# A change to a kernel

A Trainium2 kernel in raw Bass. Each change is traced through the code before it is run; then its result is given, and at the end why.

## The inputs

The reference program's inputs, by name, type and shape:

~~~text
x: float32 [32, 32, 256]
cond_2048: float32 [32, 256]
L0_cond_W_ih: float32 [256, 768]
L0_cond_W_hh: float32 [256, 768]
L0_cond_b_ih: float32 [768]
L0_cond_b_hh: float32 [768]
L0_ffn_w_router: float32 [256, 128]
L0_ffn_w_gate: float32 [256, 1024]
L0_ffn_w_up: float32 [256, 1024]
L0_ffn_w_down: float32 [128, 256]
L0_ffn_amplitudes: float32 [128, 8, 2]
L0_ffn_expert_scale: float32 [128]
L0_ffn_shared_w_gate: float32 [256, 256]
L0_ffn_shared_w_up: float32 [256, 256]
L0_ffn_shared_w_down: float32 [256, 256]
~~~

## The kernel

This version passes the check below. Parts that the changes do not touch are left out, as marked.

~~~python
from contextlib import ExitStack
import concourse.bass as bass
from concourse import mybir
F32 = mybir.dt.float32
F32R = mybir.dt.float32r
BF16 = mybir.dt.bfloat16
ALU = mybir.AluOpType
ACT = mybir.ActivationFunctionType
B, T, D = 32, 32, 256
P = 128
Q = 32
NJ = P // Q
FJ = D // NJ
KB = D // P
TC = P // B
NC = T // TC
E, K, I = 128, 8, 128
TOPK, EPS = 4, 1e-8
UW = 256
NU = K * I // UW + 1
ROUTER = 2 * UW * NU
WCOLS = ROUTER + E
RING = 2
NB = 3
LOWEST, HIGHEST = -3.0e38, 3.0e38
EARLY = 2
HN, R, Z, IN = 0, FJ, 2 * FJ, 3 * FJ
def build(nc, x, cond, w_ih, w_hh, b_ih, b_hh, w_router, w_gate, w_up, w_down, amplitudes, expert_scale,
          sw_gate, sw_up, sw_down, out):
    with ExitStack() as ctx:
        def sb(name, shape, dt=F32):
            return ctx.enter_context(nc.sbuf_tensor(name, shape, dt))
        def bank(name):
            return ctx.enter_context(nc.psum_tensor(name, [P, 512], F32))
        def sem(name):
            return ctx.enter_context(nc.semaphore(name))
        whh = sb("whh", [P, KB, 3 * D])
# ... lines 38 to 45 left out
        bh4 = sb("bh4", [NJ, 3, FJ])
        bsum = sb("bsum", [NJ, 3, 4 * FJ])
# ... lines 48 to 52 left out
        ident_r = sb("ident_r", [P, P], F32R)
# ... lines 54 to 62 left out
        xj = sb("xj", [P, T, FJ])
        xT = sb("xT", [P, T, FJ])
        xtok = sb("xtok", [P, NC, D])
        h0 = sb("h0", [P, FJ])
# ... lines 67 to 70 left out
        gi = sb("gi", [P, RING, TC, 2, 4 * FJ], F32R)
# ... lines 72 to 78 left out
        pre = sb("pre", [P, FJ])
# ... lines 80 to 106 left out
        gates = [bank("gates0"), bank("gates1")]
# ... lines 108 to 112 left out
        LOGITS, EMT, COEF = slice(0, E), slice(E, 2 * E), slice(2 * E, 2 * E + K)
        ld_bias = sem("ld_bias")
        ld_wih = sem("ld_wih")
        ld_whh = sem("ld_whh")
        ld_h0 = sem("ld_h0")
        ld_x0 = sem("ld_x0")
        ld_x1 = sem("ld_x1")
        ld_xtok = sem("ld_xtok")
        ld_mix = sem("ld_mix")
        ld_unit = [sem(f"ld_unit{u}") for u in range(NU)]
        ld_router = sem("ld_router")
# ... lines 124 to 127 left out
        xhi_ready = sem("xhi_ready")
        xlo_ready = sem("xlo_ready")
        gi_psum = sem("gi_psum")
        gi_copied = sem("gi_copied")
        gi_hi = sem("gi_hi")
        gi_lo = sem("gi_lo")
        gi_loaded = [sem(f"gi_loaded{n}") for n in range(RING)]
        omz_ready = sem("omz_ready")
        lx_ready = sem("lx_ready")
        tail_mix = sem("tail_mix")
        whh_scaled = sem("whh_scaled")
        bias_step = sem("bias_step")
        mix_step = sem("mix_step")
        x_turned = sem("x_turned")
# ... lines 142 to 146 left out
        pre_ready = sem("pre_ready")
# ... lines 148 to 168 left out
        dlo_ready = sem("dlo_ready")
        down_ready = sem("down_ready")
        out_ready = sem("out_ready")
        stored = [sem("stored0"), sem("stored1")]
        TOPK_STEPS = 7
        SPLITS = NU + 2
        block = ctx.enter_context(nc.Block())
        def rows(w, s):
            return w.rearrange("(j s c) n -> s j c n", j=NJ, s=KB)[s]
        def gi_slot(n):
            return [(0, 2 * n - 2), (0, 2 * n - 2)] if n <= EARLY else [(n - EARLY, 0), (n - EARLY, 1)]
        def gi_due(c, k):
            return [(n, a) for n in range(1, NC) for a in range(2) if gi_slot(n)[a] == (c, k)]
        def xprep_slot(n):
            return (0, 1) if n == 2 else (n - EARLY - 1, 3)
        def after(c, k):
            return (c, k - 1) if k else (c - 1, TC - 1)
        def unit_order(p):
            return list(range(NU)) if p < NC - 1 else [NU - 1] + list(range(NU - 1))
        @block.sync
        def _(sp):
            for j in range(NJ):
                sp.dma_start(xj[Q * j:Q * (j + 1), 0:2 * TC, :], x[:, 0:2 * TC, FJ * j:FJ * (j + 1)])\
                    .then_inc(ld_x0, 16)
            for s in range(KB):
                sp.dma_start(wih[:, s, :], rows(w_ih, s)).then_inc(ld_wih, 16)
            for s in range(KB):
                sp.dma_start(whh[:, s, 0:D], rows(w_hh, s)[:, :, 2 * D:3 * D]).then_inc(ld_whh, 16)
                sp.dma_start(whh[:, s, D:3 * D], rows(w_hh, s)[:, :, 0:2 * D]).then_inc(ld_whh, 16)
            for j in range(NJ):
                sp.dma_start(xj[Q * j:Q * (j + 1), 2 * TC:T, :], x[:, 2 * TC:T, FJ * j:FJ * (j + 1)])\
                    .then_inc(ld_x1, 16)
            for s in range(KB):
                sp.dma_start(wraw[:, s, ROUTER:WCOLS], rows(w_router, s)).then_inc(ld_router, 16)
            for u in range(NU):
                g, up, at = (w_gate, w_up, UW * u) if u < NU - 1 else (sw_gate, sw_up, 0)
                c0 = 2 * UW * u
                for s in range(KB):
                    sp.dma_start(wraw[:, s, c0:c0 + UW], rows(g, s)[:, :, at:at + UW]).then_inc(ld_unit[u], 16)
                    sp.dma_start(wraw[:, s, c0 + UW:c0 + 2 * UW], rows(up, s)[:, :, at:at + UW])\
                        .then_inc(ld_unit[u], 16)
            sp.dma_start(draw[:, 0, :], w_down).then_inc(ld_down, 16)
            sp.dma_start(draw[:, 1:3, :], sw_down.rearrange("(s p) n -> p s n", p=P)).then_inc(ld_down, 16)
            for t in range(TC):
                sp.dma_start(xtok[Q * t:Q * (t + 1), :, :],
                             x.rearrange("b (c t) d -> t b c d", t=TC)[t]).then_inc(ld_xtok, 16)
            def relayout(n):
                sp.wait_ge(gi_lo, 2 * n)
                if n > RING:
                    sp.wait_ge(gates_ready, TC * (n - RING + 1))
                for j in range(NJ):
                    sp.dma_start(gi[Q * j:Q * (j + 1), (n - 1) % RING].bitcast(F32)
                                 .rearrange("b t a n -> b t (a n)"),
                                 gi_halves[:, n % 2, j].bitcast(F32).rearrange("p a n -> p (a n)"))\
                        .then_inc(gi_loaded[(n - 1) % RING], 16)
            def store(p):
                sp.wait_ge(out_ready, p + 1)
                for t in range(TC):
                    sp.dma_start(out[:, TC * p + t, :], ot[Q * t:Q * (t + 1), p % 2, :])\
                        .then_inc(stored[p % 2], 16)
            for n in range(1, RING + 2):
                relayout(n)
            for p in range(NC):
                if RING + 2 + p < NC:
                    relayout(RING + 2 + p)
                store(p)
            for parity in range(2):
                sp.wait_ge(stored[parity], 16 * TC * (NC // 2))
        @block.gpsimd
        def _(pool):
# ... lines 239 to 254 left out
            def halves(t):
                c, k = t // TC, t % TC
                pool.wait_ge(hT_ready, t + 2)
                if k == 0 and c >= 2:
                    pool.wait_ge(unit_ready, NU * (c - 1))
                pool.tensor_copy(hThi[:, c % 2, :, k, :], hT[:, c % 2, :, k, :]).then_inc(hThi_ready, 1)
                pool.wait_ge(hThi_ready, t + 1)
                pool.tensor_tensor(hTlo[:, c % 2, :, k, :], hT[:, c % 2, :, k, :],
                                   hThi[:, c % 2, :, k, :].bitcast(F32), ALU.subtract).then_inc(hTlo_ready, 1)
            def mix_basis(p):
                pool.wait_ge(coef_ready, p + 1)
                pool.wait_ge(q_ready, NU * p + NU - 1)
                pool.tensor_tensor(qc[:, :].rearrange("p (k i) -> p k i", k=K),
                                   q[:, p % 2, :].rearrange("p (k i) -> p k i", k=K),
                                   coef[:, p % 2, :].rearrange("p (k o) -> p k o", o=1).to_broadcast([P, K, I]),
                                   ALU.mult).then_inc(pool_mix, 1)
                pool.wait_ge(pool_mix, 4 * p + 1)
                pool.tensor_tensor(half[:, :], qc[:, 0:4 * I], qc[:, 4 * I:8 * I], ALU.add).then_inc(pool_mix, 1)
                pool.wait_ge(pool_mix, 4 * p + 2)
                pool.tensor_tensor(quarter[:, :], half[:, 0:2 * I], half[:, 2 * I:4 * I], ALU.add)\
                    .then_inc(pool_mix, 1)
                pool.wait_ge(pool_mix, 4 * p + 3)
                if p >= 1:
                    pool.wait_ge(turned_ready, p)
                pool.tensor_tensor(mixed[:, :], quarter[:, 0:I], quarter[:, I:2 * I], ALU.add)\
                    .then_inc(pool_mix, 1)
            def lo_x(n):
                pool.wait_ge(xhi_ready, n)
                pool.tensor_tensor(x_lo[:, n % 2].rearrange("p s b t -> p t s b"),
                                   xT[:, TC * n:TC * (n + 1), :].rearrange("p t (s b) -> p t s b", s=KB),
                                   x_hi[:, n % 2].bitcast(F32).rearrange("p s b t -> p t s b"),
                                   ALU.subtract).then_inc(xlo_ready, 1)
            def lo_gi(n, a):
                pool.wait_ge(gi_hi, 2 * (n - 1) + a + 1)
                pool.tensor_tensor(gi_halves[:, n % 2, 2 * a:2 * a + 2, 1, :], gi_raw[:, 2 * a:2 * a + 2, :],
                                   gi_halves[:, n % 2, 2 * a:2 * a + 2, 0, :].bitcast(F32),
                                   ALU.subtract).then_inc(gi_lo, 1)
            pool.wait_ge(wih_split, 1)
            pool.tensor_tensor(wih_lo[:, 1, :], wih[:, 1, :], wih_hi[:, 1, :].bitcast(F32), ALU.subtract)\
                .then_inc(wih_split, 1)
            lo_x(1)
            for c in range(NC):
                for k in range(TC):
                    halves(TC * c + k)
                    for n, a in gi_due(*after(c, k)):
                        lo_gi(n, a)
                    for n in range(2, NC):
                        if xprep_slot(n) == (c, k):
                            lo_x(n)
                    if k == 0 and c >= 2:
                        mix_basis(c - 2)
            mix_basis(NC - 2)
        @block.scalar
        def _(act):
            for name, dst in ((b_ih, bi4), (b_hh, bh4)):
                act.dma_start(dst[:, :, :], name.rearrange("(g j c) -> j g c", g=3, j=NJ)).then_inc(ld_bias, 16)
            for j in range(NJ):
                act.dma_start(h0[Q * j:Q * (j + 1), :], cond[:, FJ * j:FJ * (j + 1)]).then_inc(ld_h0, 16)
            act.wait_ge(const_ready, 14)
            act.activation(ident_r[:, :], ident[:, :], ACT.Copy).then_inc(ident_ready, 1)
            act.wait_ge(ld_wih, 16 * KB)
            act.activation(wih_hi[:, :, :], wih[:, :, :], ACT.Copy).then_inc(wih_split, 1)
            def hi_x(n):
                act.wait_ge(x_turned, 1 if n == 1 else 2)
                if n >= 3:
                    act.wait_ge(gi_psum, 2 * (n - 2))
                act.activation(x_hi[:, n % 2].rearrange("p s b t -> p t s b"),
                               xT[:, TC * n:TC * (n + 1), :].rearrange("p t (s b) -> p t s b", s=KB),
                               ACT.Copy).then_inc(xhi_ready, 1)
            hi_x(1)
            act.wait_ge(ld_whh, 16 * 2 * KB)
            act.activation(whh[:, :, 0:D], whh[:, :, 0:D], ACT.Copy, scale=0.5).then_inc(whh_scaled, 1)
            act.dma_start(amp[:, :, :], amplitudes).then_inc(ld_mix, 16)
            act.dma_start(scale_e[:, :], expert_scale.rearrange("(e o) -> e o", o=1)).then_inc(ld_mix, 16)
            def evacuate_gi(n, a):
                i = 2 * (n - 1) + a
                act.wait_ge(gi_psum, i + 1)
                if i >= 2:
                    act.wait_ge(gi_lo, i - 1)
                act.activation(gi_raw[:, 2 * a:2 * a + 2, :],
                               gi_bank[a][:, :].rearrange("p (j n) -> p j n", j=2), ACT.Copy).then_inc(gi_copied, 1)
                act.wait_ge(gi_copied, i + 1)
                if n >= 3 and a == 0:
                    act.wait_ge(gi_loaded[(n - 3) % RING], 16 * NJ * ((n - 3) // RING + 1))
                act.activation(gi_halves[:, n % 2, 2 * a:2 * a + 2, 0, :], gi_raw[:, 2 * a:2 * a + 2, :],
                               ACT.Copy).then_inc(gi_hi, 1)
            def tanh_rz(t):
                act.wait_ge(gates_ready, t + 1)
                act.activation(trz[:, :], gates[t % 2][:, R:R + 2 * FJ], ACT.Tanh, scale=0.5).then_inc(rz_ready, 1)
                act.wait_ge(rz_ready, t + 1)
                act.activation(sc_mul[:, :, 1], trz[:, FJ:2 * FJ], ACT.Copy, bias=0.5, scale=-0.5)\
                    .then_inc(omz_ready, 1)
            def tanh_n(t):
                act.wait_ge(pre_ready, t + 1)
                act.activation(sc_add[:, :, 0], pre[:, :], ACT.Tanh).then_inc(n_ready, 1)
            def hi_router():
                act.wait_ge(ld_router, 16 * KB)
                act.activation(whi[:, :, ROUTER:WCOLS], wraw[:, :, ROUTER:WCOLS], ACT.Copy).then_inc(w_hi, 1)
            def hi_unit(u):
                act.wait_ge(ld_unit[u], 16 * 2 * KB)
                cols = slice(2 * UW * u, 2 * UW * (u + 1))
                act.activation(whi[:, :, cols], wraw[:, :, cols], ACT.Copy).then_inc(w_hi, 1)
            def hi_down():
                act.wait_ge(ld_down, 32)
                act.activation(dhi_w[:, :, :], draw[:, :, :], ACT.Copy).then_inc(w_hi, 1)
            def tanh_gate(n):
                act.wait_ge(unit_ready, n + 1)
                if n >= 2:
                    act.wait_ge(p1_ready, n - 1)
                act.activation(th[:, n % 2, :], unit_bank[n % NB][:, 0:UW], ACT.Tanh, scale=0.5)\
                    .then_inc(th_ready, 1)
            def copy_logits(p):
                act.wait_ge(logits_ready, p + 1)
                act.activation(lx[:, 0:E], route[:, LOGITS], ACT.Copy).then_inc(lx_ready, 1)
            def softmax_exp(p):
                act.wait_ge(topk_step, TOPK_STEPS * p + 3)
                act.activation(ex[:, :], lx[:, 0:E], ACT.Exp, bias=negmax[:, :], accum_out=exsum[:, :])\
                    .then_inc(ex_ready, 1)
            def copy_emT(p):
                act.wait_ge(emT_turned, p + 1)
                act.activation(emT[:, :], route[:, EMT], ACT.Copy).then_inc(emT_ready, 1)
            def hi_turned(p):
                act.wait_ge(turned_ready, p + 1)
                if p >= 1:
                    act.wait_ge(down_ready, p)
                act.activation(dhi[:, :, :], turned[:, 0:3 * P].rearrange("p (a b) -> p a b", a=3), ACT.Copy)\
                    .then_inc(dhi_ready, 1)
            def slot(c, k):
                p = c - 1
                if c == 0:
                    if k == 1:
                        hi_router()
                        hi_unit(0)
                    if k == 2:
                        hi_unit(1)
                        hi_unit(2)
                    if k == 3:
                        hi_unit(3)
                        hi_unit(4)
                elif k == 0:
                    copy_logits(p)
                    if p >= 1:
                        tanh_gate(NU * p - 1)
                    softmax_exp(p)
                    if p == 0:
                        hi_down()
                elif k == 1:
                    tanh_gate(NU * p)
                elif k == 2:
# ... lines 404 to 407 left out
                elif k == 3:
                    tanh_gate(NU * p + 2)
                    tanh_gate(NU * p + 3)
                for n, a in gi_due(*after(c, k)):
                    evacuate_gi(n, a)
                for n in range(2, NC):
                    if xprep_slot(n) == (c, k):
                        hi_x(n)
            for c in range(NC):
                for k in range(TC):
                    t = TC * c + k
# ... lines 419 to 433 left out
        def _(pe):
            def x_part(t):
                g = gates[t % 2]
                for j in range(NJ):
                    pe.matmul(g[Q * j:Q * (j + 1), 0:4 * FJ], pick[0:2 * Q + NJ, j, :], bias3[0:2 * Q + NJ, :],
                              start=True, stop=False, skip_group_check=True)
                for s in range(KB):
                    for j in range(NJ):
                        pe.matmul(g[Q * j:Q * (j + 1), R:4 * FJ], xT[:, t, B * s:B * (s + 1)],
                                  wih[:, s, :].rearrange("p (g j c) -> p j g c", g=3, j=NJ)[:, j],
                                  start=False, stop=False, skip_group_check=True)
            def gi_part(n, a):
                dst = gi_bank[a]
                i = 2 * (n - 1) + a
                if i >= 2:
                    pe.wait_ge(gi_copied, i - 1)
                if n == 1 and a == 0:
                    pe.wait_ge(wih_split, 3)
                if a == 0:
                    pe.wait_ge(xlo_ready, n)
                if n - EARLY >= 3:
                    if a == 0:
                        pe.wait_ge(dlo_ready, n - EARLY - 2)
                    else:
                        pe.wait_ge(out_ready, n - EARLY - 2)
                for j in range(2):
                    pe.matmul(dst[:, 4 * FJ * j:4 * FJ * (j + 1)], pick_tok[0:2 * Q + NJ, 2 * a + j, :],
                              bias3[0:2 * Q + NJ, :], start=(j == 0), stop=False, skip_group_check=True)
                for s in range(KB):
                    for st, w in ((x_hi, wih_hi), (x_hi, wih_lo), (x_lo, wih_hi)):
                        last = pe.matmul(dst[:, :].rearrange("p (j n) -> p j n", j=2)[:, :, R:4 * FJ],
                                         st[:, n % 2, s, :, :].rearrange("p b t -> p (b t)"),
                                         w[:, s, :].rearrange("p (g j c) -> p j g c", g=3, j=NJ)[:, 2 * a:2 * a + 2],
                                         start=False, stop=False, skip_group_check=True)
                last.then_inc(gi_psum, 1)
            def inject(t):
                n = t // TC
                if t % TC == 0:
                    pe.wait_ge(gi_loaded[(n - 1) % RING], 16 * NJ * ((n - 1) // RING + 1))
                for a in range(2):
                    pe.matmul(gates[t % 2][:, 0:4 * FJ], ident_r[:, :], gi[:, (n - 1) % RING, t % TC, a, :],
                              start=(a == 0), stop=False, skip_group_check=True)
            def h_part(t):
                pe.wait_ge(hT_ready, t + 1)
                g = gates[t % 2]
                for s in range(KB):
                    for j in range(NJ):
                        st = hT0[:, B * s:B * (s + 1)] if t == 0 else hT[:, (t - 1) // TC % 2, s, (t - 1) % TC, :]
                        last = pe.matmul(g[Q * j:Q * (j + 1), HN:HN + 3 * FJ], st,
                                         whh[:, s, :].rearrange("p (g j c) -> p j g c", g=3, j=NJ)[:, j],
                                         start=False, stop=(s == KB - 1), skip_group_check=True)
                last.then_inc(gates_ready, 1)
            def three(dst, p, cols, blocks):
                for s in blocks:
                    for n, (st, w) in enumerate(((hThi, whi), (hThi, wlo), (hTlo, whi))):
                        last = pe.matmul(dst, st[:, p % 2, s, :, :].rearrange("p t b -> p (t b)"), w[:, s, cols],
                                         start=(s == 0 and n == 0), stop=(s == KB - 1 and n == 2))
                return last
            def logits(p):
                pe.wait_ge(hTlo_ready, TC * (p + 1))
                if p == 0:
                    pe.wait_ge(w_lo, 1)
                else:
                    pe.wait_ge(coef_ready, p)
                three(route[:, LOGITS], p, slice(ROUTER, WCOLS), range(KB)).then_inc(logits_ready, 1)
            def unit(n, blocks):
                p = n // NU
                u = unit_order(p)[n % NU]
                if p == 0:
                    pe.wait_ge(w_lo, u + 2)
                if n >= NB and 0 in blocks:
                    pe.wait_ge(q_ready, n - NB + 1)
                last = three(unit_bank[n % NB][:, :], p, slice(2 * UW * u, 2 * UW * (u + 1)), blocks)
                if KB - 1 in blocks:
                    last.then_inc(unit_ready, 1)
            def turn_em(p):
                pe.wait_ge(topk_step, TOPK_STEPS * p + 5)
                pe.transpose(route[:, EMT], em[:, :], ident[:, :]).then_inc(emT_turned, 1)
            def coefficients(p):
                if p == 0:
                    pe.wait_ge(mix_step, 6)
                pe.wait_ge(emT_ready, p + 1)
                pe.matmul(route[:, COEF], emT[:, :], mix[:, :], start=True, stop=True).then_inc(coef_psum, 1)
            def turn_hidden(p):
                pe.wait_ge(q_ready, NU * (p + 1))
                if p < NC - 1:
                    pe.wait_ge(pool_mix, 4 * (p + 1))
                else:
                    pe.wait_ge(tail_mix, K + 1)
                n = p + 2 + EARLY
                if n < NC:
                    pe.wait_ge(gi_copied, 2 * (n - 1) + 1)
                pe.transpose(turned[:, 0:P], mixed[:, :], ident[:, :])
                pe.transpose(turned[:, P:2 * P], shared[:, p % 2, 0:P], ident[:, :])
                pe.transpose(turned[:, 2 * P:3 * P], shared[:, p % 2, P:2 * P], ident[:, :]).then_inc(turned_ready, 1)
            def project(p):
                n = p + 2 + EARLY
                if n < NC:
                    pe.wait_ge(gi_copied, 2 * n)
                if p == 0:
                    pe.wait_ge(w_lo, SPLITS)
                pe.wait_ge(dlo_ready, p + 1)
                if p >= 1:
                    pe.wait_ge(out_ready, p)
                for a in range(3):
                    for n, (st, w) in enumerate(((dhi, dhi_w), (dhi, dlo_w), (dlo, dhi_w))):
                        last = pe.matmul(down[:, 0:D], st[:, a, :], w[:, a, :],
                                         start=(a == 0 and n == 0), stop=(a == 2 and n == 2))
                last.then_inc(down_ready, 1)
# ... lines 543 to 564 left out
            pe.wait_ge(const_ready, 14)
            pe.wait_ge(bias_step, 11)
            pe.wait_ge(x_turned, 1)
            pe.wait_ge(ld_wih, 16 * KB)
            x_part(0)
            pe.wait_ge(ident_ready, 1)
            pe.wait_ge(whh_scaled, 1)
            for c in range(NC):
                for k in range(TC):
                    t = TC * c + k
                    h_part(t)
                    if t + 1 < TC:
                        x_part(t + 1)
                    elif t + 1 < T:
                        inject(t + 1)
# ... lines 580 to 594 left out
        def _(dve):
            dve.wait_ge(ld_bias, 32)
            dve.wait_ge(const_ready, 6)
            dve.tensor_scalar(bsum[:, 0, HN:HN + FJ], bh4[:, 2, :], 0.5, None, ALU.mult).then_inc(bias_step, 1)
            dve.tensor_tensor(bsum[:, 0, R:R + 2 * FJ].rearrange("j (g c) -> j g c", g=2), bi4[:, 0:2, :], bh4[:, 0:2, :],
                              ALU.add).then_inc(bias_step, 1)
            dve.tensor_copy(bsum[:, 0, IN:IN + FJ], bi4[:, 2, :]).then_inc(bias_step, 1)
            dve.wait_ge(bias_step, 3)
            for a in range(3):
                dve.tensor_copy(bpart[:, a, :], bsum[:, a, :]).then_inc(bias_step, 1)
                dve.wait_ge(bias_step, 4 + 3 * a)
                dve.tensor_copy(bias3[Q * a:Q * a + NJ, :], bpart[:, a, :]).then_inc(bias_step, 1)
                if a < 2:
                    dve.tensor_tensor(bsum[:, a + 1, :], bsum[:, a, :], bpart[:, a, :], ALU.subtract)\
                        .then_inc(bias_step, 1)
                    dve.wait_ge(bias_step, 6 + 3 * a)
            dve.wait_ge(ld_x0, 16 * NJ)
            dve.transpose(xT[:, 0:2 * TC, :].rearrange("p t f -> p (t f)"),
                          xj[:, 0:2 * TC, :].rearrange("p t f -> p (t f)")).then_inc(x_turned, 1)
            dve.wait_ge(ld_h0, 16 * NJ)
            dve.transpose(hT0[:, :], h0[:, :]).then_inc(hT_ready, 1)
            dve.tensor_scalar(hhalf[:, :], h0[:, :], 0.5, None, ALU.mult).then_inc(hhalf_ready, 1)
            dve.wait_ge(wih_split, 1)
            dve.tensor_tensor(wih_lo[:, 0, :], wih[:, 0, :], wih_hi[:, 0, :].bitcast(F32), ALU.subtract)\
                .then_inc(wih_split, 1)
            def gru_step(t):
                c, k = t // TC, t % TC
                g = gates[t % 2]
                dve.wait_ge(rz_ready, t + 1)
                dve.scalar_tensor_tensor(out=m[:, :], in0=trz[:, 0:FJ], scalar=1.0, in1=g[:, HN:HN + FJ],
                                         op0=ALU.add, op1=ALU.mult).then_inc(m_ready, 1)
                dve.wait_ge(m_ready, t + 1)
                dve.tensor_tensor(pre[:, :], m[:, :], g[:, IN:IN + FJ], ALU.add).then_inc(pre_ready, 1)
                dve.wait_ge(hhalf_ready, t + 1)
                dve.scalar_tensor_tensor(out=sc_add[:, :, 1], in0=trz[:, FJ:2 * FJ], scalar=1.0, in1=hhalf[:, :],
                                         op0=ALU.add, op1=ALU.mult).then_inc(blend_ready, 1)
                dve.wait_ge(blend_ready, t + 1)
                dve.wait_ge(n_ready, t + 1)
                dve.tensor_tensor_scan(sc_out[:, :, :].rearrange("p f a -> p (f a)"),
                                       sc_mul[:, :, :].rearrange("p f a -> p (f a)"),
                                       sc_add[:, :, :].rearrange("p f a -> p (f a)"),
                                       0.0, ALU.mult, ALU.add).then_inc(h_ready, 1)
                dve.wait_ge(h_ready, t + 1)
                if k == 0 and c >= 2:
                    dve.wait_ge(hTlo_ready, TC * (c - 1))
                dve.transpose(hT[:, c % 2, :, k, :], sc_out[:, :, 1]).then_inc(hT_ready, 1)
                dve.tensor_scalar(hhalf[:, :], sc_out[:, :, 1], 0.5, None, ALU.mult).then_inc(hhalf_ready, 1)
            def lo_router():
                dve.wait_ge(w_hi, 1)
                dve.tensor_tensor(wlo[:, :, ROUTER:WCOLS], wraw[:, :, ROUTER:WCOLS],
                                  whi[:, :, ROUTER:WCOLS].bitcast(F32), ALU.subtract).then_inc(w_lo, 1)
            def lo_unit(u):
                dve.wait_ge(w_hi, u + 2)
                cols = slice(2 * UW * u, 2 * UW * (u + 1))
                dve.tensor_tensor(wlo[:, :, cols], wraw[:, :, cols], whi[:, :, cols].bitcast(F32), ALU.subtract)\
                    .then_inc(w_lo, 1)
            def lo_down():
                dve.wait_ge(w_hi, SPLITS)
                dve.tensor_tensor(dlo_w[:, :, :], draw[:, :, :], dhi_w[:, :, :].bitcast(F32), ALU.subtract)\
                    .then_inc(w_lo, 1)
            def mixing_table():
                dve.wait_ge(ld_mix, 32)
                dve.tensor_tensor(amp2[:, :, :], amp[:, :, :], amp[:, :, :], ALU.mult).then_inc(mix_step, 1)
                dve.wait_ge(mix_step, 1)
                dve.tensor_tensor(pk[:, :], amp2[:, :, 0], amp2[:, :, 1], ALU.add).then_inc(mix_step, 1)
                dve.wait_ge(mix_step, 2)
                dve.tensor_reduce(psum_k[:, :], pk[:, :], mybir.AxisListType.X, ALU.add).then_inc(mix_step, 1)
                dve.wait_ge(mix_step, 3)
                dve.tensor_scalar(prec[:, :], psum_k[:, :], EPS, None, ALU.add).then_inc(mix_step, 1)
                dve.wait_ge(mix_step, 4)
                dve.reciprocal(prec[:, :], prec[:, :]).then_inc(mix_step, 1)
                dve.wait_ge(mix_step, 5)
                dve.tensor_scalar(mix[:, :], pk[:, :], prec[:, :], scale_e[:, :], ALU.mult, ALU.mult)\
                    .then_inc(mix_step, 1)
            def gated_p1(n):
                dve.wait_ge(th_ready, n + 1)
                if n >= 2:
                    dve.wait_ge(q_ready, n - 1)
                dve.scalar_tensor_tensor(out=p1[:, n % 2, :], in0=th[:, n % 2, :], scalar=1.0,
                                         in1=unit_bank[n % NB][:, 0:UW], op0=ALU.add, op1=ALU.mult)\
                    .then_inc(p1_ready, 1)
            def gated_q(n):
                p = n // NU
                u = unit_order(p)[n % NU]
                dve.wait_ge(p1_ready, n + 1)
                if n % NU == 0 and p >= 2:
                    dve.wait_ge(pool_mix, 4 * (p - 2) + 1)
                dst = q[:, p % 2, UW * u:UW * (u + 1)] if u < NU - 1 else shared[:, p % 2, :]
                dve.scalar_tensor_tensor(out=dst, in0=p1[:, n % 2, :], scalar=0.5, in1=unit_bank[n % NB][:, UW:2 * UW],
                                         op0=ALU.mult, op1=ALU.mult).then_inc(q_ready, 1)
            def topk_max(p):
                dve.wait_ge(lx_ready, p + 1)
                dve.max(v8[:, :], lx[:, 0:E]).then_inc(topk_step, 1)
            def topk_keys(p):
                dve.wait_ge(topk_step, TOPK_STEPS * p + 1)
                dve.tensor_scalar(negmax[:, :], v8[:, 0:1], -1.0, None, ALU.mult).then_inc(topk_step, 1)
                dve.tensor_copy(keys[:, 0:TOPK], v8[:, 0:TOPK]).then_inc(topk_step, 1)
            def topk_mark(p):
                dve.wait_ge(topk_step, TOPK_STEPS * p + 3)
                dve.match_replace(out=marked[:, :], in_to_replace=keys[:, :], in_values=lx[:, :],
                                  imm_value=HIGHEST).then_inc(topk_step, 1)
            def topk_em(p):
                dve.wait_ge(topk_step, TOPK_STEPS * p + 4)
                dve.wait_ge(ex_ready, p + 1)
                dve.scalar_tensor_tensor(out=em[:, :], in0=marked[:, 0:E], scalar=HIGHEST, in1=ex[:, :],
                                         op0=ALU.is_equal, op1=ALU.mult, accum_out=sum4[:, :]).then_inc(topk_step, 1)
            def topk_den(p):
                dve.wait_ge(topk_step, TOPK_STEPS * p + 5)
                dve.scalar_tensor_tensor(out=den[:, :], in0=exsum[:, :], scalar=EPS, in1=sum4[:, :],
                                         op0=ALU.mult, op1=ALU.add).then_inc(topk_step, 1)
            def topk_rec(p):
                dve.wait_ge(topk_step, TOPK_STEPS * p + 6)
                dve.reciprocal(rec[:, :], den[:, :]).then_inc(topk_step, 1)
            def mix_pair(u):
                p = NC - 1
                dve.wait_ge(q_ready, NU * p + u + 2)
                for k in (2 * u, 2 * u + 1):
                    qk, ck = q[:, p % 2, I * k:I * (k + 1)], coef[:, p % 2, k:k + 1]
                    if k == 0:
                        dve.wait_ge(coef_ready, NC)
                        dve.wait_ge(turned_ready, NC - 1)
                        dve.memset(mixed[:, :], 0.0).then_inc(tail_mix, 1)
                    dve.wait_ge(tail_mix, k + 1)
                    dve.scalar_tensor_tensor(out=mixed[:, :], in0=qk, scalar=ck, in1=mixed[:, :],
                                             op0=ALU.mult, op1=ALU.add).then_inc(tail_mix, 1)
            def scale_coefficients(p):
                dve.wait_ge(topk_step, TOPK_STEPS * (p + 1))
                dve.wait_ge(coef_psum, p + 1)
                dve.tensor_scalar(coef[:, p % 2, :], route[:, COEF], rec[:, :], None, ALU.mult)\
                    .then_inc(coef_ready, 1)
            def lo_turned(p):
                dve.wait_ge(dhi_ready, p + 1)
                dve.tensor_tensor(dlo[:, :, :], turned[:, 0:3 * P].rearrange("p (a b) -> p a b", a=3),
                                  dhi[:, :, :].bitcast(F32), ALU.subtract).then_inc(dlo_ready, 1)
            def residual(p):
                dve.wait_ge(down_ready, p + 1)
                if p == 0:
                    dve.wait_ge(ld_xtok, 16 * TC)
                if p >= 2:
                    dve.wait_ge(stored[p % 2], 16 * TC * (p // 2))
                dve.tensor_tensor(ot[:, p % 2, :], down[:, 0:D], xtok[:, p, :], ALU.add).then_inc(out_ready, 1)
            def slot(c, k):
                p = c - 1
                if c == 0:
                    if k == 0:
                        dve.wait_ge(ld_x1, 16 * NJ)
                        dve.transpose(xT[:, 2 * TC:T, :].rearrange("p t f -> p (t f)"),
                                      xj[:, 2 * TC:T, :].rearrange("p t f -> p (t f)")).then_inc(x_turned, 1)
                        mixing_table()
                    if k == 1:
                        lo_router()
                        lo_unit(0)
                    if k == 2:
                        lo_unit(1)
                        lo_unit(2)
                    if k == 3:
                        lo_unit(3)
                        lo_unit(4)
                elif k == 0:
                    topk_max(p)
                    if p >= 1:
                        gated_p1(NU * p - 1)
                    topk_keys(p)
                    if p >= 1:
                        gated_q(NU * p - 1)
                    topk_mark(p)
                    if p == 0:
                        lo_down()
                elif k == 1:
                    topk_em(p)
                    gated_p1(NU * p)
# ... lines 766 to 778 left out
                    gated_q(NU * p + 3)
                    if p >= 1:
                        residual(p - 1)
            for c in range(NC):
                for k in range(TC):
                    gru_step(TC * c + k)
                    slot(c, k)
# ... lines 786 to 813 left out
_INS = ['x', 'cond_2048', 'L0_cond_W_ih', 'L0_cond_W_hh', 'L0_cond_b_ih', 'L0_cond_b_hh', 'L0_ffn_w_router',
        'L0_ffn_w_gate', 'L0_ffn_w_up', 'L0_ffn_w_down', 'L0_ffn_amplitudes', 'L0_ffn_expert_scale',
        'L0_ffn_shared_w_gate', 'L0_ffn_shared_w_up', 'L0_ffn_shared_w_down']
_OUT = ((B, T, D), 'float32')
def kernel(**inputs):
# ... lines 819 to 824 left out
    for name in _INS:
        a = _np.ascontiguousarray(inputs[name])
        arrays[f"in_{name}_dram"] = a
        args.append(nc.dram_tensor(f"in_{name}_dram", a.shape, _mybir.dt.from_np(a.dtype), kind="ExternalInput").ap())
    shape, dtype = _OUT
    out = nc.dram_tensor("out_0_dram", shape, _mybir.dt.from_np(_np.dtype(dtype)), kind="ExternalOutput").ap()
# ... lines 831 to 834 left out
~~~

## The check

Each version is built for the chip and then run in the instruction-level simulator with its race detector on. The run must end, and the outputs must be finite and agree with the reference within bounds. A version can fail by a data race, a semaphore race, a deadlock, NaN or inf, wrong values, a read of memory that it has not written, or a refusal by the build. The simulator fills memory that was never written with NaN and refuses most reads of bytes that still belong to an earlier tile.

## Change 1, to the kernel above

~~~diff
--- before.py
+++ after.py
@@ -23,7 +23,7 @@
 RING = 2
 NB = 3
 LOWEST, HIGHEST = -3.0e38, 3.0e38
-EARLY = 2
+FIRST = 2
 HN, R, Z, IN = 0, FJ, 2 * FJ, 3 * FJ
 def build(nc, x, cond, w_ih, w_hh, b_ih, b_hh, w_router, w_gate, w_up, w_down, amplitudes, expert_scale,
           sw_gate, sw_up, sw_down, out):
@@ -117,6 +117,7 @@
         ld_h0 = sem("ld_h0")
         ld_x0 = sem("ld_x0")
         ld_x1 = sem("ld_x1")
+        ld_x2 = sem("ld_x2")
         ld_xtok = sem("ld_xtok")
         ld_mix = sem("ld_mix")
         ld_unit = [sem(f"ld_unit{u}") for u in range(NU)]
@@ -135,7 +136,6 @@
         omz_ready = sem("omz_ready")
         lx_ready = sem("lx_ready")
         tail_mix = sem("tail_mix")
-        whh_scaled = sem("whh_scaled")
         bias_step = sem("bias_step")
         mix_step = sem("mix_step")
         x_turned = sem("x_turned")
@@ -175,12 +175,16 @@
         block = ctx.enter_context(nc.Block())
         def rows(w, s):
             return w.rearrange("(j s c) n -> s j c n", j=NJ, s=KB)[s]
-        def gi_slot(n):
-            return [(0, 2 * n - 2), (0, 2 * n - 2)] if n <= EARLY else [(n - EARLY, 0), (n - EARLY, 1)]
+        def gi_slot(n, a):
+            early = {(FIRST, 0): (0, 1), (FIRST, 1): (0, 2), (FIRST + 1, 0): (0, 3), (FIRST + 1, 1): (1, 0)}
+            return early.get((n, a), (n - 2, a))
+        def gi_index(n, a):
+            return 2 * (n - FIRST) + a
         def gi_due(c, k):
-            return [(n, a) for n in range(1, NC) for a in range(2) if gi_slot(n)[a] == (c, k)]
-        def xprep_slot(n):
-            return (0, 1) if n == 2 else (n - EARLY - 1, 3)
+            return [(n, a) for n in range(FIRST, NC) for a in range(2) if gi_slot(n, a) == (c, k)]
+        def x_due(c, k):
+            early = {FIRST: (0, 0), FIRST + 1: (0, 2)}
+            return [n for n in range(FIRST, NC) if early.get(n, (n - 3, 3)) == (c, k)]
         def after(c, k):
             return (c, k - 1) if k else (c - 1, TC - 1)
         def unit_order(p):
@@ -196,7 +200,7 @@
                 sp.dma_start(whh[:, s, 0:D], rows(w_hh, s)[:, :, 2 * D:3 * D]).then_inc(ld_whh, 16)
                 sp.dma_start(whh[:, s, D:3 * D], rows(w_hh, s)[:, :, 0:2 * D]).then_inc(ld_whh, 16)
             for j in range(NJ):
-                sp.dma_start(xj[Q * j:Q * (j + 1), 2 * TC:T, :], x[:, 2 * TC:T, FJ * j:FJ * (j + 1)])\
+                sp.dma_start(xj[Q * j:Q * (j + 1), 2 * TC:4 * TC, :], x[:, 2 * TC:4 * TC, FJ * j:FJ * (j + 1)])\
                     .then_inc(ld_x1, 16)
             for s in range(KB):
                 sp.dma_start(wraw[:, s, ROUTER:WCOLS], rows(w_router, s)).then_inc(ld_router, 16)
@@ -207,30 +211,33 @@
                     sp.dma_start(wraw[:, s, c0:c0 + UW], rows(g, s)[:, :, at:at + UW]).then_inc(ld_unit[u], 16)
                     sp.dma_start(wraw[:, s, c0 + UW:c0 + 2 * UW], rows(up, s)[:, :, at:at + UW])\
                         .then_inc(ld_unit[u], 16)
+            for j in range(NJ):
+                sp.dma_start(xj[Q * j:Q * (j + 1), 4 * TC:T, :], x[:, 4 * TC:T, FJ * j:FJ * (j + 1)])\
+                    .then_inc(ld_x2, 16)
             sp.dma_start(draw[:, 0, :], w_down).then_inc(ld_down, 16)
             sp.dma_start(draw[:, 1:3, :], sw_down.rearrange("(s p) n -> p s n", p=P)).then_inc(ld_down, 16)
             for t in range(TC):
                 sp.dma_start(xtok[Q * t:Q * (t + 1), :, :],
                              x.rearrange("b (c t) d -> t b c d", t=TC)[t]).then_inc(ld_xtok, 16)
             def relayout(n):
-                sp.wait_ge(gi_lo, 2 * n)
-                if n > RING:
+                sp.wait_ge(gi_lo, gi_index(n, 1) + 1)
+                if n >= FIRST + RING:
                     sp.wait_ge(gates_ready, TC * (n - RING + 1))
                 for j in range(NJ):
-                    sp.dma_start(gi[Q * j:Q * (j + 1), (n - 1) % RING].bitcast(F32)
+                    sp.dma_start(gi[Q * j:Q * (j + 1), n % RING].bitcast(F32)
                                  .rearrange("b t a n -> b t (a n)"),
                                  gi_halves[:, n % 2, j].bitcast(F32).rearrange("p a n -> p (a n)"))\
-                        .then_inc(gi_loaded[(n - 1) % RING], 16)
+                        .then_inc(gi_loaded[n % RING], 16)
             def store(p):
                 sp.wait_ge(out_ready, p + 1)
                 for t in range(TC):
                     sp.dma_start(out[:, TC * p + t, :], ot[Q * t:Q * (t + 1), p % 2, :])\
                         .then_inc(stored[p % 2], 16)
-            for n in range(1, RING + 2):
-                relayout(n)
+            relayout(FIRST)
+            relayout(FIRST + 1)
             for p in range(NC):
-                if RING + 2 + p < NC:
-                    relayout(RING + 2 + p)
+                if FIRST + 2 + p < NC:
+                    relayout(FIRST + 2 + p)
                 store(p)
             for parity in range(2):
                 sp.wait_ge(stored[parity], 16 * TC * (NC // 2))
@@ -279,28 +286,26 @@
                 pool.tensor_tensor(mixed[:, :], quarter[:, 0:I], quarter[:, I:2 * I], ALU.add)\
                     .then_inc(pool_mix, 1)
             def lo_x(n):
-                pool.wait_ge(xhi_ready, n)
+                pool.wait_ge(xhi_ready, n - FIRST + 1)
                 pool.tensor_tensor(x_lo[:, n % 2].rearrange("p s b t -> p t s b"),
                                    xT[:, TC * n:TC * (n + 1), :].rearrange("p t (s b) -> p t s b", s=KB),
                                    x_hi[:, n % 2].bitcast(F32).rearrange("p s b t -> p t s b"),
                                    ALU.subtract).then_inc(xlo_ready, 1)
             def lo_gi(n, a):
-                pool.wait_ge(gi_hi, 2 * (n - 1) + a + 1)
+                pool.wait_ge(gi_hi, gi_index(n, a) + 1)
                 pool.tensor_tensor(gi_halves[:, n % 2, 2 * a:2 * a + 2, 1, :], gi_raw[:, 2 * a:2 * a + 2, :],
                                    gi_halves[:, n % 2, 2 * a:2 * a + 2, 0, :].bitcast(F32),
                                    ALU.subtract).then_inc(gi_lo, 1)
             pool.wait_ge(wih_split, 1)
             pool.tensor_tensor(wih_lo[:, 1, :], wih[:, 1, :], wih_hi[:, 1, :].bitcast(F32), ALU.subtract)\
                 .then_inc(wih_split, 1)
-            lo_x(1)
             for c in range(NC):
                 for k in range(TC):
                     halves(TC * c + k)
                     for n, a in gi_due(*after(c, k)):
                         lo_gi(n, a)
-                    for n in range(2, NC):
-                        if xprep_slot(n) == (c, k):
-                            lo_x(n)
+                    for n in x_due(c, k):
+                        lo_x(n)
                     if k == 0 and c >= 2:
                         mix_basis(c - 2)
             mix_basis(NC - 2)
@@ -308,34 +313,30 @@
         def _(act):
             for name, dst in ((b_ih, bi4), (b_hh, bh4)):
                 act.dma_start(dst[:, :, :], name.rearrange("(g j c) -> j g c", g=3, j=NJ)).then_inc(ld_bias, 16)
-            for j in range(NJ):
-                act.dma_start(h0[Q * j:Q * (j + 1), :], cond[:, FJ * j:FJ * (j + 1)]).then_inc(ld_h0, 16)
+            act.dma_start(h0[:, :], cond.rearrange("b (j c) -> j b c", j=NJ)).then_inc(ld_h0, 16)
             act.wait_ge(const_ready, 14)
             act.activation(ident_r[:, :], ident[:, :], ACT.Copy).then_inc(ident_ready, 1)
             act.wait_ge(ld_wih, 16 * KB)
             act.activation(wih_hi[:, :, :], wih[:, :, :], ACT.Copy).then_inc(wih_split, 1)
             def hi_x(n):
-                act.wait_ge(x_turned, 1 if n == 1 else 2)
-                if n >= 3:
-                    act.wait_ge(gi_psum, 2 * (n - 2))
+                act.wait_ge(x_turned, max(2, n - 1))
+                if n >= FIRST + 2:
+                    act.wait_ge(gi_psum, gi_index(n - 2, 1) + 1)
                 act.activation(x_hi[:, n % 2].rearrange("p s b t -> p t s b"),
                                xT[:, TC * n:TC * (n + 1), :].rearrange("p t (s b) -> p t s b", s=KB),
                                ACT.Copy).then_inc(xhi_ready, 1)
-            hi_x(1)
-            act.wait_ge(ld_whh, 16 * 2 * KB)
-            act.activation(whh[:, :, 0:D], whh[:, :, 0:D], ACT.Copy, scale=0.5).then_inc(whh_scaled, 1)
             act.dma_start(amp[:, :, :], amplitudes).then_inc(ld_mix, 16)
             act.dma_start(scale_e[:, :], expert_scale.rearrange("(e o) -> e o", o=1)).then_inc(ld_mix, 16)
             def evacuate_gi(n, a):
-                i = 2 * (n - 1) + a
+                i = gi_index(n, a)
                 act.wait_ge(gi_psum, i + 1)
                 if i >= 2:
                     act.wait_ge(gi_lo, i - 1)
                 act.activation(gi_raw[:, 2 * a:2 * a + 2, :],
                                gi_bank[a][:, :].rearrange("p (j n) -> p j n", j=2), ACT.Copy).then_inc(gi_copied, 1)
                 act.wait_ge(gi_copied, i + 1)
-                if n >= 3 and a == 0:
-                    act.wait_ge(gi_loaded[(n - 3) % RING], 16 * NJ * ((n - 3) // RING + 1))
+                if n >= FIRST + 2 and a == 0:
+                    act.wait_ge(gi_loaded[n % RING], 16 * NJ * ((n - FIRST) // RING))
                 act.activation(gi_halves[:, n % 2, 2 * a:2 * a + 2, 0, :], gi_raw[:, 2 * a:2 * a + 2, :],
                                ACT.Copy).then_inc(gi_hi, 1)
             def tanh_rz(t):
@@ -384,20 +385,15 @@
                 if c == 0:
                     if k == 1:
                         hi_router()
+                    if k == 2:
                         hi_unit(0)
-                    if k == 2:
+                    if k == 3:
                         hi_unit(1)
-                        hi_unit(2)
-                    if k == 3:
-                        hi_unit(3)
-                        hi_unit(4)
                 elif k == 0:
                     copy_logits(p)
                     if p >= 1:
                         tanh_gate(NU * p - 1)
                     softmax_exp(p)
-                    if p == 0:
-                        hi_down()
                 elif k == 1:
                     tanh_gate(NU * p)
                 elif k == 2:
@@ -408,11 +404,12 @@
                 elif k == 3:
                     tanh_gate(NU * p + 2)
                     tanh_gate(NU * p + 3)
+                if c == 1:
+                    (lambda: hi_unit(2), lambda: hi_unit(3), lambda: hi_unit(4), hi_down)[k]()
                 for n, a in gi_due(*after(c, k)):
                     evacuate_gi(n, a)
-                for n in range(2, NC):
-                    if xprep_slot(n) == (c, k):
-                        hi_x(n)
+                for n in x_due(c, k):
+                    hi_x(n)
             for c in range(NC):
                 for k in range(TC):
                     t = TC * c + k
@@ -444,18 +441,16 @@
                                   start=False, stop=False, skip_group_check=True)
             def gi_part(n, a):
                 dst = gi_bank[a]
-                i = 2 * (n - 1) + a
+                i = gi_index(n, a)
                 if i >= 2:
                     pe.wait_ge(gi_copied, i - 1)
-                if n == 1 and a == 0:
+                if i == 0:
                     pe.wait_ge(wih_split, 3)
                 if a == 0:
-                    pe.wait_ge(xlo_ready, n)
-                if n - EARLY >= 3:
-                    if a == 0:
-                        pe.wait_ge(dlo_ready, n - EARLY - 2)
-                    else:
-                        pe.wait_ge(out_ready, n - EARLY - 2)
+                    pe.wait_ge(xlo_ready, n - FIRST + 1)
+                c = gi_slot(n, a)[0]
+                if c >= 3:
+                    pe.wait_ge(out_ready if a else dlo_ready, c - 2)
                 for j in range(2):
                     pe.matmul(dst[:, 4 * FJ * j:4 * FJ * (j + 1)], pick_tok[0:2 * Q + NJ, 2 * a + j, :],
                               bias3[0:2 * Q + NJ, :], start=(j == 0), stop=False, skip_group_check=True)
@@ -469,9 +464,9 @@
             def inject(t):
                 n = t // TC
                 if t % TC == 0:
-                    pe.wait_ge(gi_loaded[(n - 1) % RING], 16 * NJ * ((n - 1) // RING + 1))
+                    pe.wait_ge(gi_loaded[n % RING], 16 * NJ * ((n - FIRST) // RING + 1))
                 for a in range(2):
-                    pe.matmul(gates[t % 2][:, 0:4 * FJ], ident_r[:, :], gi[:, (n - 1) % RING, t % TC, a, :],
+                    pe.matmul(gates[t % 2][:, 0:4 * FJ], ident_r[:, :], gi[:, n % RING, t % TC, a, :],
                               start=(a == 0), stop=False, skip_group_check=True)
             def h_part(t):
                 pe.wait_ge(hT_ready, t + 1)
@@ -520,16 +515,16 @@
                     pe.wait_ge(pool_mix, 4 * (p + 1))
                 else:
                     pe.wait_ge(tail_mix, K + 1)
-                n = p + 2 + EARLY
+                n = p + 4
                 if n < NC:
-                    pe.wait_ge(gi_copied, 2 * (n - 1) + 1)
+                    pe.wait_ge(gi_copied, gi_index(n, 0) + 1)
                 pe.transpose(turned[:, 0:P], mixed[:, :], ident[:, :])
                 pe.transpose(turned[:, P:2 * P], shared[:, p % 2, 0:P], ident[:, :])
                 pe.transpose(turned[:, 2 * P:3 * P], shared[:, p % 2, P:2 * P], ident[:, :]).then_inc(turned_ready, 1)
             def project(p):
-                n = p + 2 + EARLY
+                n = p + 4
                 if n < NC:
-                    pe.wait_ge(gi_copied, 2 * n)
+                    pe.wait_ge(gi_copied, gi_index(n, 1) + 1)
                 if p == 0:
                     pe.wait_ge(w_lo, SPLITS)
                 pe.wait_ge(dlo_ready, p + 1)
@@ -568,12 +563,12 @@
             pe.wait_ge(ld_wih, 16 * KB)
             x_part(0)
             pe.wait_ge(ident_ready, 1)
-            pe.wait_ge(whh_scaled, 1)
+            pe.wait_ge(ld_whh, 16 * 2 * KB)
             for c in range(NC):
                 for k in range(TC):
                     t = TC * c + k
                     h_part(t)
-                    if t + 1 < TC:
+                    if t + 1 < TC * FIRST:
                         x_part(t + 1)
                     elif t + 1 < T:
                         inject(t + 1)
@@ -595,7 +590,7 @@
         def _(dve):
             dve.wait_ge(ld_bias, 32)
             dve.wait_ge(const_ready, 6)
-            dve.tensor_scalar(bsum[:, 0, HN:HN + FJ], bh4[:, 2, :], 0.5, None, ALU.mult).then_inc(bias_step, 1)
+            dve.tensor_copy(bsum[:, 0, HN:HN + FJ], bh4[:, 2, :]).then_inc(bias_step, 1)
             dve.tensor_tensor(bsum[:, 0, R:R + 2 * FJ].rearrange("j (g c) -> j g c", g=2), bi4[:, 0:2, :], bh4[:, 0:2, :],
                               ALU.add).then_inc(bias_step, 1)
             dve.tensor_copy(bsum[:, 0, IN:IN + FJ], bi4[:, 2, :]).then_inc(bias_step, 1)
@@ -624,7 +619,8 @@
                 dve.scalar_tensor_tensor(out=m[:, :], in0=trz[:, 0:FJ], scalar=1.0, in1=g[:, HN:HN + FJ],
                                          op0=ALU.add, op1=ALU.mult).then_inc(m_ready, 1)
                 dve.wait_ge(m_ready, t + 1)
-                dve.tensor_tensor(pre[:, :], m[:, :], g[:, IN:IN + FJ], ALU.add).then_inc(pre_ready, 1)
+                dve.scalar_tensor_tensor(out=pre[:, :], in0=m[:, :], scalar=0.5, in1=g[:, IN:IN + FJ],
+                                         op0=ALU.mult, op1=ALU.add).then_inc(pre_ready, 1)
                 dve.wait_ge(hhalf_ready, t + 1)
                 dve.scalar_tensor_tensor(out=sc_add[:, :, 1], in0=trz[:, FJ:2 * FJ], scalar=1.0, in1=hhalf[:, :],
                                          op0=ALU.add, op1=ALU.mult).then_inc(blend_ready, 1)
@@ -639,6 +635,10 @@
                     dve.wait_ge(hTlo_ready, TC * (c - 1))
                 dve.transpose(hT[:, c % 2, :, k, :], sc_out[:, :, 1]).then_inc(hT_ready, 1)
                 dve.tensor_scalar(hhalf[:, :], sc_out[:, :, 1], 0.5, None, ALU.mult).then_inc(hhalf_ready, 1)
+            def turn_x(t0, t1, loaded):
+                dve.wait_ge(loaded, 16 * NJ)
+                dve.transpose(xT[:, t0:t1, :].rearrange("p t f -> p (t f)"),
+                              xj[:, t0:t1, :].rearrange("p t f -> p (t f)")).then_inc(x_turned, 1)
             def lo_router():
                 dve.wait_ge(w_hi, 1)
                 dve.tensor_tensor(wlo[:, :, ROUTER:WCOLS], wraw[:, :, ROUTER:WCOLS],
@@ -737,19 +737,14 @@
                 p = c - 1
                 if c == 0:
                     if k == 0:
-                        dve.wait_ge(ld_x1, 16 * NJ)
-                        dve.transpose(xT[:, 2 * TC:T, :].rearrange("p t f -> p (t f)"),
-                                      xj[:, 2 * TC:T, :].rearrange("p t f -> p (t f)")).then_inc(x_turned, 1)
-                        mixing_table()
+                        turn_x(2 * TC, 4 * TC, ld_x1)
                     if k == 1:
                         lo_router()
+                        mixing_table()
+                    if k == 2:
                         lo_unit(0)
-                    if k == 2:
+                    if k == 3:
                         lo_unit(1)
-                        lo_unit(2)
-                    if k == 3:
-                        lo_unit(3)
-                        lo_unit(4)
                 elif k == 0:
                     topk_max(p)
                     if p >= 1:
@@ -758,8 +753,6 @@
                     if p >= 1:
                         gated_q(NU * p - 1)
                     topk_mark(p)
-                    if p == 0:
-                        lo_down()
                 elif k == 1:
                     topk_em(p)
                     gated_p1(NU * p)
@@ -779,6 +772,11 @@
                     gated_q(NU * p + 3)
                     if p >= 1:
                         residual(p - 1)
+                if c == 1:
+                    (lambda: lo_unit(2), lambda: lo_unit(3), lambda: lo_unit(4), lo_down)[k]()
+                for n in x_due(c, k):
+                    if n >= FIRST + 2:
+                        turn_x(TC * n, TC * (n + 1), ld_x2)
             for c in range(NC):
                 for k in range(TC):
                     gru_step(TC * c + k)
~~~

### Trace

1. Diff, hunk by hunk.
 - `EARLY` becomes `FIRST`; `ld_x2` is added; `whh_scaled` is removed.
 - `gi_slot(n, a)`, `gi_index`, `gi_due` and `x_due` renumber the gi work to begin at n=2.
 - sync: `xj` is loaded in three parts, with `ld_x1` for t 8..15 and `ld_x2` for 16..31. `relayout` uses slot `n % RING` and new counts.
 - gpsimd: `lo_x` and `lo_gi` get new counts; `lo_x(1)` is gone.
 - scalar: the `h0` load becomes one DMA. `hi_x` and `evacuate_gi` get new counts. The `whh` scaling is gone, and `hi_unit`/`hi_down` are spread over c=0 and c=1.
 - tensor: `gi_part`, `inject`, `turn_hidden` and `project` get new counts. It waits on `ld_whh`, and `x_part` runs up to t=7.
 - vector: `bsum` HN is unscaled and `pre` takes 0.5. `turn_x` is added, and `lo_unit`, `lo_down` and `mixing_table` move.

2. Names. After `EARLY` is removed, does any printed line still use it, or `whh_scaled` or `xprep_slot`? `turn_hidden` and `project` now say `n = p + 4`, and all printed callers of `gi_slot` pass two arguments. No stale use is printed.

3. Gate arithmetic. Formerly HN columns were halved in both `whh` and the bias. Now `m = (trz+1)*g[HN]` holds twice r times the full term, and `scalar=0.5, ... op0=ALU.mult, op1=ALU.add` gives 0.5*m + IN. The same value follows. The gi path takes its HN bias from the same `bias3`, so it agrees as well.

4. `whh` load. Four DMAs of 16 bring `ld_whh` to 64, and the tensor engine waits `16 * 2 * KB` = 64. This is the full count, which the Trainium skill's DMA page requires before data counts as landed.

5. `x_part` for t=4..7 reads `xT[:, t]`. The first transpose covers `0:2 * TC` = 0..7 and the engine waits `x_turned` 1. Gate bank t%2 is rewritten after `h_part` has waited `hT_ready`, which follows the vector reads of the previous step in that bank. Closed.

6. `x_turned` values. The first transpose gives 1, slot (0,0) gives 2, then n=4 at (1,3) gives 3, and n=7 at (4,3) gives 6. `max(2, n - 1)` yields 2, 2, 3, 4, 5, 6 for n=2..7, which matches. `turn_x(..., ld_x2)` waits 64 against four DMAs of 16.

7. Could `hi_x(2)` in scalar slot (0,0) wait on a vector slot that itself needs `tanh_n(0)`? The scalar loop is left out. However, `softmax_exp` in scalar slot (c,0) already waits on `topk_keys` in vector slot (c,0), so that pattern is satisfied if the scalar slot follows `tanh_n`. No cycle is shown.

8. gi trips.
 - n=2, a=0: index 0, tensor slot (0,1), `xlo_ready` 1 from `lo_x(2)` at pool (0,0).
 - n=3: `xlo_ready` 2 from pool (0,2). Its half 0 has index 2 and waits `gi_copied` 1, from scalar (0,2).
 - n=4: `hi_x` waits `gi_psum` 2, i.e. both halves of n=2. `evacuate_gi` waits `gi_loaded[0]` 16*4*1 = 64.
 - n=7: `gi_loaded[1]` 16*4*2 = 128, i.e. n=3 and n=5 loaded.

9. `relayout(4)` waits `gi_lo` 6 and `gates_ready` 12. Twelve covers t=8..11, the users of slot 0. `inject(8)` waits `gi_loaded[0]` 64 and `inject(28)` waits 64*3 = 192 on slot 1. n=3, 5, 7 are three loads, so the counts agree. Two relayouts on one semaphore do not overlap, because evacuation of n waits for the load of n-2.

10. Shared banks. `turn_hidden(0)` waits `gi_copied` 5 and `project(0)` waits 6, the halves of n=4. `gi_part` at c=3 waits `dlo_ready` 1 and `out_ready` 1. These are the former events under new numbers.

11. Weight splits. `w_hi` reaches 7 in the order router, units 0..4, down; `w_lo` follows in the same order. Scalar slot (c,k), in c=0 and c=1, does each high half, and vector slot (c,k) the matching low half. The tensor slot lines are left out, but nothing printed needs a low half earlier than it can be made.

12. The `h0` load. The new line is `act.dma_start(h0[:, :], cond.rearrange("b (j c) -> j b c", j=NJ)).then_inc(ld_h0, 16)`. The source is [4, 32, 64] and the destination [128, 64], 8192 elements each, and partition 32j+b takes cond[b, 64j..]. Is that shape pair refused? `sp.dma_start(wih[:, s, :], rows(w_ih, s))` also pairs [128, 768] with [4, 32, 768] in the version that passes, so a refusal is not indicated.

13. Count on `ld_h0`. The former loop ran NJ = 4 times and gave 64. The new line runs once and gives 16. The consumer is `dve.wait_ge(ld_h0, 16 * NJ)`, just before `dve.transpose(hT0[:, :], h0[:, :])`. NJ = P // Q = 4, so it waits for 64. Does a hunk alter that line? The vector hunks cover the `bsum` lines and then resume inside `gru_step`; the wait lies between them, unaltered. No printed line adds another increment. The former total met 64 exactly from the four DMAs.

14. Consequence. The vector queue stops at 16 < 64, before `hT_ready` gets its first increment. `h_part(0)` waits `hT_ready` 1, `tanh_rz(0)` waits `gates_ready` 1, `halves(0)` waits `hT_ready` 2, and sync waits `gi_lo` 2 in `relayout(2)`. Scalar cannot pass `tanh_rz(0)`. All five queues stand, with every DMA already finished.

15. Weighing. The gi renumbering, the riskiest rewrite, closes by its counts. The `ld_h0` shortfall holds on every schedule and comes before any compute step of the recurrence. The forecast is that the run never ends: a hang on `ld_h0`.

Verdict before the run: it deadlocks (chance of passing: 3 in 100).

### Result

The version deadlocked.

~~~text
DeadlockException: Deadlock detected!
simulate(): machine quiescent with 70 timeline(s) still parked — deadlock:
  core 0 I-2038: parked on SemWait { wait: SyncWait { sync_type: semaphore, id: 103, ant_name: Some("ld_h0"), wait_mode: sem_ge_imm, wait_value: Some(64), wait_reg: None }, receive_overhead_ns: 7 }
  core 0 I-211: parked on SemWait { wait: SyncWait { sync_type: semaphore, id: 142, ant_name: Some("hT_ready"), wait_mode: sem_ge_imm, wait_value: Some(2), wait_reg: None }, receive_overhead_ns: 35 }
[cut]
~~~

## Trying a fix

Step 13 found this fault: `ld_h0` is parked at wait value 64 while the one `h0` load supplies 16. The `hT_ready` wait for 2 is downstream; the rest is cut. The wait must match the merged DMA, so its count becomes 16.

~~~diff
--- before.py
+++ after.py
@@ -607,5 +607,5 @@
             dve.transpose(xT[:, 0:2 * TC, :].rearrange("p t f -> p (t f)"),
                           xj[:, 0:2 * TC, :].rearrange("p t f -> p (t f)")).then_inc(x_turned, 1)
-            dve.wait_ge(ld_h0, 16 * NJ)
+            dve.wait_ge(ld_h0, 16)
             dve.transpose(hT0[:, :], h0[:, :]).then_inc(hT_ready, 1)
             dve.tensor_scalar(hhalf[:, :], h0[:, :], 0.5, None, ALU.mult).then_inc(hhalf_ready, 1)
~~~

The single DMA brings `ld_h0` to exactly 16, its full count, so the transpose of `h0` starts only after all data has landed and `hT_ready` can rise. The hang hid everything after it: the renumbered gi trips, the later weight splits and the left-out slot lines now run for the first time. Their printed counts close, so a second fault is possible but unlikely. Chance of passing: 89 in 100.

The patched version passed the check.

The pass confirms that the full count of the merged load is 16 and that no second fault hid behind the hang in the simulator; the patched version was not run on a chip. The patch cures the fault and gives up neither an overlap nor a part of the change: the transpose still waits for all of `h0`. Restoring the loop of four loads would also meet the old wait, but would undo that hunk.

## Why change 1 failed

The deciding rule comes from the code: a wait must not exceed the sum of the increments that can reach it. The Trainium skill's page "DMA: Bandwidth & Descriptors" supplies the other half: the full 16 of a DMA means that all its data has landed, so a wait for 16 is enough on `ld_h0`, which no other printed DMA increments. Before the change, the loop over `NJ` protected these lines, because load and wait took their totals from the same name. By that arithmetic a chip would hang too; not run.

The trace in hindsight. Step 13 decided it, and its arithmetic holds. One phrase in step 14 is false: "with every DMA already finished". Only the issued ones can be; the 24 relayout DMAs (6 trips × 4) and 32 store DMAs (8 × 4) were never issued.

Steps 7 and 14 leaned on the left-out scalar loop, and step 11 on left-out tensor slots. The patched version's pass settles, for the simulator, the doubts of steps 7, 11 and 12, including the merged DMA's shape pairing, and supports the renumbered counts of steps 6 and 8 to 10. The trace named no second fault, and the run showed none.

To carry over. When several DMAs that increment one semaphore are merged into one, recount the total and compare it with every wait on that semaphore, including waits that the diff does not show as changed.
